# A change to a kernel

A Trainium2 kernel in raw Bass. Each change is traced through the code before it is run; then its result is given, and at the end why.

## The inputs

From the reference program:

~~~python
kernel_name = 'mk_decoder_postln_d1_seqx_r2_31b922'
~~~

The reference program's inputs, by name, type and shape:

~~~text
x: float32 [16, 224, 512]
ctx_2048: float32 [16, 750, 1024]
mask_BxS2_if0: int32 [16, 750]
L0_attn_norm_w: float32 [512]
L0_attn_in_proj_w: float32 [2048, 512]
L0_attn_conv_w: float32 [1024, 4]
L0_attn_conv_b: float32 [1024]
L0_attn_x_proj_w: float32 [64, 1024]
L0_attn_dt_proj_w: float32 [1024, 32]
L0_attn_dt_proj_b: float32 [1024]
L0_attn_A_log: float32 [1024, 16]
L0_attn_Dp: float32 [1024]
L0_attn_out_proj_w: float32 [512, 1024]
L0_xattn_W_in: float32 [512, 512]
L0_xattn_b_in: float32 [512]
L0_xattn_g_res: float32 [512]
L0_xattn_g_init: float32 [1024]
L0_ffn_Wr: float32 [512, 8]
L0_ffn_W1: float32 [8, 512, 2048]
L0_ffn_W2: float32 [8, 2048, 512]
~~~

## The kernel

This version passes the check below. Parts that the changes do not touch are left out, as marked.

~~~python
def build_decoder(nc, t):
    from contextlib import ExitStack
    import concourse.bass as bass
    from concourse import mybir
    fp32, fp32r, i32 = mybir.dt.float32, mybir.dt.float32r, mybir.dt.int32
    ALU, ACT, AX = mybir.AluOpType, mybir.ActivationFunctionType, mybir.AxisListType.X
    NB, L, D = t["x"].shape
    P = 128
    H = L // 2
    DC = D // P
    DI = t["w_out"].shape[0]
    KB = DI // P
    PAIRS = KB // 2
    NS = t["a_log"].shape[1] // KB
# ... lines 15 to 17 left out
    E, _, F = t["w1"].shape
    CAP = NB * L // E
    CM = CAP // H
    FK = F // P
    GF = 4
    NG = FK // GF
    ROW = D + 4
    QN = 4
# ... lines 26 to 35 left out
    LAST = NB - 1
    EXP_SET, LN_SET, SILU_SET = "natural_log_exp_and_others", "natural_log", "silu_and_others"
    ctx = ExitStack()
    with ctx:
        def sb(name, shape, dt=fp32):
            return ctx.enter_context(nc.sbuf_tensor(name, shape, dt))
        def sem(name):
            return ctx.enter_context(nc.semaphore(name))
# ... lines 44 to 62 left out
        ident, ones = const(P), const(P)
        before = const(H)
# ... lines 65 to 68 left out
        token0, s_iota = const(2 * NB).rearrange("p (b h) -> p b h", b=NB), const(2)
# ... lines 70 to 74 left out
        def part(n):
            at[0] += n
            return small[:, at[0] - n:at[0]]
# ... lines 78 to 80 left out
        norm_w, g_res = part(DC), part(DC)
        g_bc = sb("g_bc", [H, D])
        wr = sb("wr_sb", [P, DC, E])
# ... lines 84 to 92 stand in the diff
        lg = sb("lg", [H, 2, 2, E])
        rt = sb("rt", [H, 4, 2])
        slot_i = sb("slot_i", [H, 2], i32)
# ... lines 96 to 98 left out
        with nc.sbuf_tensor("arena", [P, size[0]], fp32) as arena:
            pass
        DIGITS = -(-PL // H) * NB * (L // 16 + 16)
        with nc.sbuf_tensor("up_to_rows", [P, plan["x_res"][0]], fp32), nc.sbuf_tensor("digits", [P, DIGITS], fp32) as digits:
# ... lines 103 to 112 left out
        gate = flat("gate").rearrange("p (w k l) -> p w k l", w=2, k=KB)
# ... lines 114 to 118 left out
        w_out = flat("w_out").rearrange("p (k d) -> p k d", k=KB)
# ... lines 120 to 124 left out
        hT = flat("hT").rearrange("p (h c l) -> p h c l", h=2, c=DC)
# ... lines 126 to 133 left out
        w1, w1_hi, w1_lo, w2, w2_hi, w2_lo = [[] for _ in range(6)]
        EARLY = 0
        NW = DC * GF * P
        for g in range(NG):
            with nc.sbuf_tensor(f"weights{g}", [P, 2 * NW], fp32) as as_loaded:
# ... lines 139 to 144 left out
        xe_hi, xe_lo = [moe(f"xe_{part}", DC * CAP).rearrange("p (c n) -> p c n", c=DC) for part in ("hi", "lo")]
        HR = 4
        h_hi, h_lo = [moe(f"hidden_{part}", HR * CAP).rearrange("p (f n) -> p f n", f=HR) for part in ("hi", "lo")]
        xrow = [moe(f"xrow{k}", CM * ROW).rearrange("p (m d) -> p m d", m=CM) for k in range(2)]
# ... lines 149 to 151 left out
        r32 = lambda ap: ap.bitcast(fp32r)
# ... lines 153 to 163 left out
        pl_w = arena[0:NB, plan["u"][0]:plan["u"][0] + PL]
        ring = ctx.enter_context(nc.psum_tensor("ring", [P, 2, 1024], fp32))
        yb = [ctx.enter_context(nc.psum_tensor(f"y{i}", [P, 512], fp32)) for i in range(2)]
# ... lines 167 to 172 stand in the diff
        out_rows = t["out"].rearrange("b l d -> (b l) d")
        s_cst, s_small, s_win, s_winz, s_wx, s_wrest, s_pl, s_bidx, s_digit, s_rows, s_prefill = map(sem, (
            "cst_loaded", "small_loaded", "w_in_loaded", "w_in_z_loaded", "w_x_loaded", "rest_loaded", "patch_lens_loaded", "numbers_ready",
            "digit_step", "masks_stored", "slots_prefilled"))
        s_pat, s_plstep, s_mask, s_wxi, s_wz, s_wxa, s_a0, s_aneg = map(sem, (
# ... lines 178 to 180 left out
        w_full = [sem(f"work_full{k}") for k in range(4)]
# ... lines 182 to 187 left out
        decay_ready, u_ready, scan_done, p_ready, pooled_ready, sum_done, y_done, skip_ready, multiplied, y_plain = map(sem, (
# ... lines 189 to 192 left out
        mv_step, n1_step, n2_step, normed, token_set, hx_ready, out0_ready, out0_stored = map(sem, (
            "moments_step", "norm1_step", "norm2_step", "rows_normalised", "token_set", "hx_ready", "out0_ready", "out0_stored"))
        rt_step, ex_ready, scattered = map(sem, ("router_step", "router_exp_ready", "rows_scattered"))
        row_loaded = [sem("row_loaded0"), sem("row_loaded1")]
        w_loaded = [sem(f"weights_loaded{g}") for g in range(NG)]
        w_hi, w1_split, w2_split = map(sem, ("weights_hi", "w1_split", "w2_split"))
        t_full, t_hi, t_split, h_full, hid_hi, hid_split, h_used, o_full, o_copied, b_full, o_free = map(sem, (
# ... lines 200 to 205 stand in the diff
                eng.wait_ge(s, value)
# ... lines 207 to 211 left out
        PE_AT = {"xi0.0": 0, "xi0.1": 0.01, "xi1.0": 0.02, "xi1.1": 1, "xi2.0": 1.01, "xi2.1": 1.02, "tx0": 4, "tx1": 4.01,
# ... lines 213 to 217 left out
        ACT_AT = {"norm2.0": 1, "tap0": 3, "drop0": 3.01, "norm2.1": 4, "tap1": 4.01, "tap2": 4.02, "tx0": 5, "tx1": 5.01,
                  "drop1": 6, "sq0": 7, "tap3": 8, "sq1": 9, "skip1": 9.01, "exp": 11, "silu": 11.01, "hx0": 12, "xp": 14,
                  "skip2": 15, "sp0": 16, "t0": 17, "sp1": 18, "z0": 19, "depool": 21, "z1": 23, "hx1": 23.01, "z2": 24,
                  "t1": 24.01, "sp2": 25, "skip3": 26, "z3": 27, "square": 27.01, "sp3": 28, "logs": 30, "skip0": 31}
        DVE_AT = {"norm21.0": 1, "norm21.1": 1.01, "norm21.2": 2, "conv0.1": 3, "conv0.2": 3.01, "conv0.3": 3.02,
# ... lines 223 to 229 left out
        POOL_AT = {"delta1": 4, "delta2": 4.01, "delta3": 12, "scatter": 24, "ctx": 30, "delta0": 32, "xn": 32.01}
        in_order = lambda names: {name: k for k, name in enumerate(names.split())}
        PE_FIRST = in_order("""xi0.0 xi0.1 xi1.0 xi1.1 xi2.0 xi2.1 xi3.0 xi3.1 counts z0.0 z0.1 xp dt0 dt1 dt2 dt3 ssq z1.0 z1.1 z2.0
                               z2.1 z3.0 z3.1 plain""")
# ... lines 234 to 245 stand in the diff
        AHEAD = {"ssq": 2, "xi0": 1, "xi1": 1, "xi2": 1, "xi3": 1, "xp": 1, "dt0": 1, "dt1": 1, "dt2": 1, "dt3": 1,
                 "z0": 1, "z1": 1, "z2": 1, "z3": 1,
                 "plug": -1, "out0": -1, "out1": -1, "t0": -1, "t1": -1, "xatt0": -1, "xatt1": -1,
                 "tx0": -2, "tx1": -2, "rt": -2, "rank": -2}
        FULL0, FIRST = 2, -2
        bank_of = {n: k for k, names in enumerate(BANKS) for n in names}
# ... lines 252 to 260 stand in the diff
        def job(step, name):
            k = bank_of[name]
            if isinstance(step, int):
                k = next(k for k in range(4) if name in jobs_of[step][k])
                return k, base_of[step][k] + jobs_of[step][k].index(name)
            m = len(BANKS[k])
            return k, step * m + (base_of[FULL0][k] + BANKS[k].index(name) - FULL0 * m)
# ... lines 268 to 305 left out
        def woven(side, main, scan, after=None):
# ... lines 307 to 316 left out
        def together(at, *parts):
            due = [next(part, None) for part in parts]
            while any(due):
                first = min((i for i, name in enumerate(due) if name), key=lambda i: at[due[i]])
                yield at[due[first]]
                due[first] = next(parts[first], None)
# ... lines 323 to 325 left out
        def _(sp):
# ... lines 327 to 397 left out
            def load_rows(e, par):
                sp.dma_start(xrow[par][0:H], xe_dram.rearrange("(e m q) d -> e q m d", q=H, m=CM)[e]
                             ).then_inc(row_loaded[par], 16)
# ... lines 401 to 412 left out
            sp.wait_ge(sum_done, NB * SLOTS)
            sp.wait_ge(out0_stored, NB * 32 - 32)
            for g in range(EARLY):
# ... lines 416 to 422 stand in the diff
            load_expert(1, 1)
# ... lines 424 to 430 left out
        def _(act):
# ... lines 432 to 454 left out
            def routed_rows(e, h):
# ... lines 456 to 459 left out
                nc.scalar.activation(v[:, 3:4], v[:, 2:3], ACT.Exp, scale=-0.5).then_inc(n2_step, 1)
                nc.scalar.activation(v[:, 4:5], v[:, 0:1], ACT.Copy, scale=-1.0).then_inc(n2_step, 1)
                act.wait_ge(n2_step, n + 3)
                nc.scalar.activation(v[:, 5:6], v[:, 4:5], ACT.Copy, scale=v[:, 3:4]).then_inc(n2_step, 1)
                nc.scalar.activation(v[:, 6:7], v[:, 1:2], ACT.Ln, scale=1.0 + 1e-5, bias=eps_sq[0:H]).then_inc(n2_step, 1)
# ... lines 465 to 472 stand in the diff
                v = ln[:, 2 + h]
                act.wait_ge(n2_step, e * 14 + (7 * h + 7))
                nc.scalar.activation(hx[0:H, h], r[0:H, h], ACT.Identity, scale=v[:, 7:8], bias=v[:, 8:9]).then_inc(out0_ready, 1)
                act.wait_ge(out0_ready, e * 2 + (h + 1))
                act.dma_start(out_rows[bass.ds(e * L + h * H, H), :], hx[0:H, h]).then_inc(out0_stored, 16)
# ... lines 478 to 505 left out
            def context_squares(e, j):
                if j == 0:
                    act.wait_ge(ctx_loaded, e * 16 + 16)
                for half in (1, 0):
                    nc.scalar.activation(ctxt[0:H, j, D:2 * D], ctxt[0:H, j, half * D:half * D + D], ACT.Square,
                                         accum_out=cs[:, j, half:half + 1]).then_inc(ctx_step, 1)
                    act.wait_ge(ctx_step, e * 11 + (4 * j + 2 - half))
                nc.scalar.activation(cs[:, j, 2:3], cs[:, j, 0:1], ACT.Identity, bias=cs[:, j, 1:2]).then_inc(ctx_step, 1)
                act.wait_ge(ctx_step, e * 11 + (4 * j + 3))
                nc.scalar.activation(cs[:, j, 3:4], cs[:, j, 2:3], ACT.Ln, scale=1.0 / DCTX, bias=eps[0:H]).then_inc(ctx_step, 1)
# ... lines 516 to 559 left out
            def z_copied(b, par, j):
                if j == 0 and stages(b)[3]:
                    k, n = job(b, "out1")
# ... lines 563 to 568 stand in the diff
                first = isinstance(b, int) and b == -1
                def weights():
                    yield "w_z"
# ... lines 572 to 582 stand in the diff
                        yield f"tx{h}"
                        rows_transposed(b, f"tx{h}", h)
                    yield "exp"
# ... lines 586 to 594 stand in the diff
                        yield f"tap{j}"
                        last_tap(b, par, j)
                def silus():
                    yield "silu"
                    gates(b, par)
                def channels():
# ... lines 601 to 604 left out
                def steps():
# ... lines 606 to 608 left out
                def gate_inputs():
# ... lines 610 to 612 left out
                def residuals():
# ... lines 614 to 616 left out
                def context():
# ... lines 618 to 629 stand in the diff
                    if scan and pro:
                        k, n = job(b, "z3")
                        act.wait_ge(w_full[k], n + 1)
                    nc.scalar.activation(squared(b), xT, ACT.Square).then_inc(sq_ready, 1)
                def skips():
# ... lines 635 to 637 left out
                def first_skip():
                    yield "skip0"
                    skip_columns(nxt, 1 - par, 0)
# ... lines 641 to 650 stand in the diff
                    if s - 2 in POOLED:
# ... lines 652 to 658 left out
                    for i in range(QN):
                        n = k * NS + q * QN + i
                        last = nc.scalar.activation(decays[s % 2][:, i * L:(i + 1) * L], delta[:, k, :], ACT.Exp,
                                                    scale=a_neg[:, n:n + 1])
                    last.then_inc(decay_ready, 1)
                woven(side(b, par), main, stages(b)[2])
# ... lines 665 to 674 stand in the diff
                act.wait_ge(me_step, e * (2 * CM) + (2 * m + 1))
                nc.scalar.activation(mln[:, 3:4], mln[:, 2:3], ACT.Exp, scale=-0.5).then_inc(me_step, 1)
            def copy_results(e):
                for c in (0, 2):
                    act.wait_ge(o_full, e * DC + (c + 1))
                    if c == 0 and (not isinstance(e, int) or e > 0):
                        act.wait_ge(b_full, e * CM)
                    nc.scalar.activation(oT[:, c, :], o_bank[c][:, 0:CAP], ACT.Copy).then_inc(o_copied, 1)
# ... lines 683 to 689 stand in the diff
                if later:
                    copy_results(e - 1)
                for f in range(FK):
# ... lines 693 to 699 left out
                    nc.scalar.activation(r32(h_hi[:, f % HR, :]), h_bank[f % 2][:, 0:CAP], ACT.Relu).then_inc(hid_hi, 1)
                    g = f // GF + 2
                    if f % GF in (1, 2) and not (last and g >= NG):
                        split_weights(e + g // NG, g % NG, f % GF - 1)
                    if later and 2 <= f < 2 + CM:
# ... lines 705 to 712 stand in the diff
            expert(0)
# ... lines 714 to 717 left out
            for m in range(CM):
# ... lines 719 to 724 stand in the diff
                pool.wait_ge(sp_ready, tt * 2 + (j // 2 + 1))
                nc.gpsimd.tensor_tensor(w1p[:, k], w1p[:, k], corr, ALU.subtract).then_inc(dl_step, 1)
# ... lines 727 to 733 left out
            def side(b, par):
                pre, pro, scan, epi, tail = stages(b)
# ... lines 736 to 743 left out
                def scatter():
                    yield "scatter"
                    pool.wait_ge(rt_step, e2 * 13 + 13)
                    job_copied(pool, b, "rank")
                    pool.wait_ge(normed, e2 * 2 + 2)
                    pool.wait_ge(token_set, e2 + 1)
                    apart(pool)
# ... lines 751 to 757 stand in the diff
                    pool.wait_ge(ctx_step, e * 11 + 8)
                    if isinstance(b, int) and b == 1:
                        pool.wait_ge(s_wrest, 16 * 6)
                    v = ctxt[0:H, :, 0:D]
                    nc.gpsimd.tensor_tensor(v, v, g_bc[:].unsqueeze(1).to_broadcast([H, 2, D]), ALU.mult).then_inc(ctx_ready, 1)
                def next_rows():
                    yield "xn"
                    pool.wait_ge(rinv_ready, b + 3)
                    if pro:
                        k, n = job(b, "z3")
# ... lines 768 to 774 stand in the diff
                    k, q = s // Q, s % Q
                    need(pool, sum_done, b * SLOTS + s - UB + 1)
                    if isinstance(b, int) and b == 0 and s == 0:
# ... lines 778 to 811 left out
        def _(dve):
# ... lines 813 to 855 left out
            def moments(e, k, h, step_of, name, piece):
                n = e * 8 + 2 * k
                yield f"{piece}.1"
                job_copied(dve, step_of, name)
                nc.vector.bn_stats(st[:], r[0:H, h]).then_inc(mv_step, 1)
                yield f"{piece}.2"
# ... lines 862 to 874 stand in the diff
                    dve.wait_ge(gate_ready, b + 1)
                v = gate[:, par, 2 * j:2 * j + 2, :]
                nc.vector.tensor_tensor(v, v, yb[j % 2][:, 0:2 * L].rearrange("p (k l) -> p k l", k=2), ALU.mult).then_inc(y_done, 1)
# ... lines 878 to 905 left out
            def best_expert(b, e2, n):
# ... lines 907 to 925 left out
                nc.vector.tensor_tensor(lg[:, 0], logits, best, ALU.subtract).then_inc(free, 1)
            def chance(e2, n):
                yield "chance.0"
                dve.wait_ge(ex_ready, e2 + 1)
# ... lines 930 to 937 stand in the diff
                both = lambda i: bank[0:H, i * 2 * E:(i + 1) * 2 * E].rearrange("p (h e) -> p h e", h=2)
                own, place = both(2), bank[0:H, 6 * E:6 * E + 4].rearrange("p (i h) -> p i h", i=2)
                nc.vector.tensor_tensor(own, onehot[:], both(0), ALU.mult).then_inc(rt_step, 1)
                nc.vector.tensor_copy(before_n[:], bank[0:H, 2 * E:3 * E]).then_inc(rt_step, 1)
                yield "slots.1"
                dve.wait_ge(rt_step, n + 9)
                nc.vector.tensor_reduce(place[:, 0], own, AX, ALU.add).then_inc(rt_step, 1)
                yield "slots.2"
                dve.wait_ge(rt_step, n + 11)
                nc.vector.tensor_scalar(place[:, 1], place[:, 0], float(CAP), NO_SLOT, ALU.is_ge, ALU.mult).then_inc(rt_step, 1)
                nc.vector.tensor_tensor(rt[:, 3, :], place[:, 0], rt[:, 1, :], ALU.add).then_inc(rt_step, 1)
                yield "slots.3"
                dve.wait_ge(rt_step, n + 13)
                nc.vector.tensor_tensor(slot_i[:], place[:, 1], rt[:, 3, :], ALU.add).then_inc(free, 1)
            def patches(b, e):
                bank, free = job_full(dve, b, "plug")
                dve.wait_ge(g_exp, e + 1)
                for c in range(2):
# ... lines 956 to 961 stand in the diff
                n = e2 * 13
                first = isinstance(b, int) and b == -1
                def last_gate():
                    yield "gate3"
                    gated(e, 1 - par, PAIRS - 1)
                def gates():
                    for j in range(PAIRS - 1):
                        yield f"gate{j}"
# ... lines 970 to 982 stand in the diff
                    yield from layer_norm2(b, e, 0)
# ... lines 984 to 990 left out
                def context_weights():
                    yield "w_xa"
                    dve.wait_ge(s_wrest, 16 * 6)
                    for c in range(DC):
                        nc.vector.tensor_scalar(w_xa[:, c, :], w_xa[:, c, :], g_res[:, c:c + 1], None, ALU.mult).then_inc(s_wxa, 1)
# ... lines 996 to 1003 stand in the diff
                    q = s % Q
# ... lines 1005 to 1021 left out
                woven(side(b, par), main, stages(b)[2], product)
# ... lines 1023 to 1043 stand in the diff
                    dve.wait_ge(o_full, e * DC + (c + 1))
                    if c == 1 and (not isinstance(e, int) or e > 0):
                        dve.wait_ge(b_full, e * CM)
                    nc.vector.tensor_copy(oT[:, c, :], o_bank[c][:, 0:CAP]).then_inc(o_copied, 1)
# ... lines 1048 to 1063 left out
            def expert(e, par, last=False):
# ... lines 1065 to 1067 left out
                for f in range(FK):
# ... lines 1069 to 1077 left out
                    g = f // GF + 2
                    if f % GF in (2, 3) and not (last and g >= NG):
# ... lines 1080 to 1087 stand in the diff
            expert(0, 0)
# ... lines 1089 to 1099 left out
        @block.tensor
# ... lines 1101 to 1108 stand in the diff
                bank, full = start_job(step, name)
                for c in range(DC):
                    last = nc.tensor.transpose(bank[:, c * H:(c + 1) * H], src[:, c * P:(c + 1) * P], ident[0:H, 0:H])
                last.then_inc(full, 1)
# ... lines 1113 to 1129 left out
            def dt_project(step, j):
                bank, full = start_job(step, f"dt{j}")
                job_copied(pe, step, "xp")
                for i in range(2):
# ... lines 1134 to 1152 stand in the diff
                if isinstance(b, int) and b == 1:
                    pe.wait_ge(s_wxa, DC)
                bank, full = start_job(b, f"xatt{h}")
# ... lines 1156 to 1164 left out
                for c in range(h + 1):
                    rows = H + (c == 0)
                    last = nc.tensor.matmul(o, decay[0:rows, c, h * H:(h + 1) * H], ctxt[0:rows, c, 0:D], start=False, stop=(c == h))
                last.then_inc(full, 1)
            def patches_to_here(b, e):
                bank, full = start_job(b, "plug")
                if e == 0:
                    pe.wait_ge(s_mask, 16)
                for c in range(2):
# ... lines 1174 to 1187 stand in the diff
                cols = bank[0:H, 0:3 * E].rearrange("p (i e) -> p i e", i=3)
                nc.tensor.matmul(cols, ident[0:H, 0:H], before_n[:].unsqueeze(1).to_broadcast([H, 3, E]), start=True, stop=False)
# ... lines 1190 to 1192 left out
            def channels(b, nxt, par):
                bank, full = start_job(b, "xp")
# ... lines 1195 to 1200 left out
                last.then_inc(full, 1)
            def squares(b):
                bank, full = start_job(b, "ssq")
                pe.wait_ge(sq_ready, b + 3)
# ... lines 1205 to 1210 stand in the diff
                def inputs():
                    for j in range(PAIRS):
                        yield from in_project(b, f"xi{j}", j, 0)
                def gate_inputs():
# ... lines 1215 to 1231 left out
                def steps():
                    yield "xp"
                    channels(b, nxt, par)
                    for j in range(PAIRS):
# ... lines 1236 to 1252 stand in the diff
                def context():
# ... lines 1254 to 1257 left out
                    for h in range(2):
                        yield from cross(b, h)
# ... lines 1260 to 1267 stand in the diff
                    k, q = s // Q, s % Q
# ... lines 1269 to 1318 left out
            def rows_back(e, m):
                if m == 0:
                    pe.wait_ge(o_copied, e * DC + DC)
                if m >= 2:
                    pe.wait_ge(o_free, e * CM + (m - 1))
                for c in range(DC):
# ... lines 1325 to 1337 stand in the diff
                for m in range(CM):
# ... lines 1339 to 1359 left out
def kernel(**inputs):
# ... lines 1361 to 1365 left out
    NB, L, D = g["x"].shape
    P, H, E, R = 128, L // 2, g["L0_ffn_Wr"].shape[1], g["L0_attn_dt_proj_w"].shape[1]
# ... lines 1368 to 1372 left out
    rows = np.arange(H)
# ... lines 1374 to 1411 left out
~~~

## The check

Each version is built for the chip and then run in the instruction-level simulator with its race detector on. The run must end, and the outputs must be finite and agree with the reference within bounds. A version can fail by a data race, a semaphore race, a deadlock, NaN or inf, wrong values, a read of memory that it has not written, or a refusal by the build. The simulator fills memory that was never written with NaN and refuses most reads of bytes that still belong to an earlier tile.

## Change 1, to the kernel above

~~~diff
--- before.py
+++ after.py
@@ -84,9 +84,11 @@
         rinv = sb("rinv", [P, 2, L])
         dbl = sb("dbl", [3 * R, L])
         x2e = sb("x2e", [H, 2, ROW])
+        x2e_last = sb("x2e_last", [H, 2, ROW])
         decay = sb("decay", [H + 1, 2, L])
         mask = sb("mask", [H, 2, NB])
         st = sb("st", [H, 6])
+        routed = lambda e2: x2e_last if e2 == LAST else x2e
         ln = sb("ln", [H, 4, 9])
         cs = sb("cs", [H, 2, 5])
         onehot = sb("onehot", [H, 2, E])
@@ -167,6 +169,7 @@
         wb = [ctx.enter_context(nc.psum_tensor(f"work{i}", [P, 512], fp32)) for i in range(2)]
         o_bank = [ring[:, 0, 0:512], ring[:, 0, 512:1024], ring[:, 1, 0:512], ring[:, 1, 512:1024]]
         job_bank, h_bank, t_bank = wb + yb, wb, yb
+        turned_in = lambda e, m: (t_bank + h_bank)[m] if isinstance(e, int) and e == 0 else t_bank[m % 2]
         bc_dram = dram("bc_rows", (2, 2 * NS, L))
         mask_dram = dram("mask_rows", (L, NB))
         xe_dram = dram("expert_rows", (E * CAP, ROW))
@@ -200,6 +203,8 @@
             "xeT_full", "xeT_hi", "xeT_split", "hidden_full", "hidden_hi", "hidden_split", "hidden_used", "o_full", "o_copied", "rows_back", "o_free"))
         mm_step, me_step, ids_ready = map(sem, ("moe_moments_step", "moe_rstd_step", "ids_ready"))
         out_scattered = [sem("out_scattered0"), sem("out_scattered1")]
+        last_clear = sem("last_rows_cleared")
+        first_rows = [sem(f"first_rows{m}") for m in range(CM)]
         wait_kept = sem("wait_kept")
         def need(eng, s, value):
             if not isinstance(value, int) or value > 0:
@@ -234,12 +239,25 @@
         ACT_FIRST = in_order("""w_z tap0 tap1 tap2 tap3 silu z0 square xp sp0 sp1 sp2 sp3 z1 logs skip0 z2 z3""")
         DVE_FIRST = in_order("""conv0.1 conv0.2 conv0.3 conv1.1 conv1.2 conv1.3 conv2.1 conv2.2 conv2.3 conv3.1
                                 conv3.2 conv3.3 counted corr0 corr1 corr2 corr3""")
-        PE_DRAIN = in_order("""out0.0 out0.1 tx0 plug out0.2 out0.3 out1.0 out1.1 out1.2 out1.3 tx1 rt t0 rank t1 xatt0.0 xatt0.1
-                               xatt0.2 xatt1.0 xatt1.1 xatt1.2""")
-        ACT_DRAIN = in_order("""norm2.0 drop0 tx0 norm2.1 drop1 sq0 sq1 depool tx1 hx0 t0 hx1 t1 exp""")
-        DVE_DRAIN = in_order("""norm21.0 gate3 norm21.1 norm21.2 res0.0 patches res0.1 res0.2 res1.0 res1.1 res1.2 best.0
-                                best.1 best.2 best.3 best.4 chance.0 chance.1 slots.0 slots.1 slots.2 slots.3 norm20.0 norm20.1
-                                norm20.2""")
+        PE_LAST = {"tx0": 4, "tx1": 4.01, "rt": 4.02, "out0.0": 6, "out0.1": 7, "out0.2": 7.01, "out0.3": 7.02, "out1.0": 7.03,
+                   "out1.1": 7.04, "out1.2": 9, "out1.3": 9.01, "t0": 11.5, "rank": 12.2, "t1": 14, "plug": 14.5, "xatt0.0": 17,
+                   "xatt0.1": 17.5, "xatt0.2": 18.5, "xatt1.0": 18.6, "xatt1.1": 19, "xatt1.2": 20, "last0.0": 24, "last1.0": 25,
+                   "last0.1": 26, "last1.1": 27, "last0.2": 29, "last1.2": 30, "next0": 30.01}
+        ACT_LAST = {"norm2.0": 1, "drop0": 3, "norm2.1": 4, "tx0": 5, "tx1": 5.01, "drop1": 6, "sq0": 7, "sq1": 9, "skip1": 9.01,
+                    "hx0": 10.5, "exp": 11, "silu": 11.01, "t0": 12, "hx1": 13, "t1": 14.5, "skip2": 15, "depool": 15.5,
+                    "next2.0": 22, "drop_next0": 23, "next2.1": 24, "drop_next1": 25, "skip3": 26, "sq_next0": 28, "sq_next1": 29}
+        DVE_LAST = {"norm21.0": 1, "norm21.1": 1.01, "norm21.2": 2, "gate3": 5, "best.0": 6, "best.1": 6.01, "best.2": 7, "best.3": 7.01, "best.4": 7.02, "res0.0": 9, "res0.1": 9.01,
+                    "res0.2": 9.02, "res1.0": 11, "res1.1": 11.01, "res1.2": 11.02, "chance.0": 12, "chance.1": 12.01, "gate0": 13,
+                    "slots.0": 13.01, "slots.1": 13.02, "slots.2": 14, "slots.3": 14.01, "patches": 17, "norm20.0": 20,
+                    "norm20.1": 20.01, "norm20.2": 20.02, "last1.0": 22, "last1.1": 22.01, "last1.2": 22.02, "gate1": 24, "gate2": 29}
+        POOL_LAST = {"delta1": 4, "delta2": 4.01, "ctx": 11, "delta3": 12, "scatter": 16}
+        PE_DRAIN = in_order("""plug out0.3 tx0 tx1 out1.3 rt t0 xatt0.0 rank t1 xatt0.1 xatt0.2 xatt1.0 xatt1.1 xatt1.2""")
+        ACT_DRAIN = in_order("""tx0 depool tx1 hx0 t0 hx1 exp t1 w1_hi""")
+        ACT_END = in_order("""norm2.0 drop0 w2_hi tx0 norm2.1 tx1 drop1 exp""")
+        DVE_DRAIN = in_order("""gate3 patches res0.0 res0.1 res0.2 res1.0 res1.1 res1.2 best.0 best.1 best.2 best.3 best.4
+                                chance.0 chance.1 slots.0 slots.1 slots.2 slots.3 norm20.0 norm20.1 norm20.2 w1_lo""")
+        DVE_END = in_order("""norm21.0 norm21.1 norm21.2 w2_lo best.0 best.1 best.2 best.3 best.4 slots.0 slots.1 slots.2 slots.3
+                              chance.0 chance.1""")
         POOL_DRAIN = in_order("""ctx scatter""")
         FIRST_PART = lambda at, job: at[job if job in at else job + ".0"]
         BANKS = tuple(tuple(sorted((j for j in JOB_BANK if JOB_BANK[j] == k), key=lambda j: FIRST_PART(PE_AT, j))) for k in range(4))
@@ -252,9 +270,9 @@
         jobs_of = {s: [[n for n in names if 0 <= s + AHEAD[n] < NB] for names in BANKS] for s in range(FIRST, NB + 2)}
         first_jobs = sorted(sum(jobs_of[-1], []), key=lambda j: FIRST_PART(PE_FIRST, j))
         jobs_of[-1] = [first_jobs[k::4] for k in range(4)]
-        for s in (NB, NB + 1):
-            last_jobs = sorted(sum(jobs_of[s], []), key=lambda j: FIRST_PART(PE_DRAIN, j))
-            jobs_of[s] = [last_jobs[k::4] for k in range(4)]
+        jobs_of[LAST] = [sorted(names, key=lambda j: FIRST_PART(PE_LAST, j)) for names in jobs_of[LAST]]
+        jobs_of[NB] = [["out0", "t0", "xatt0"], ["out1", "t1", "xatt1"], ["tx0", "plug", "rt"], ["tx1", "rank"]]
+        jobs_of[NB + 1] = [["rt"], ["rank"], ["tx1"], ["tx0"]]
         base_of = {FIRST: [0] * len(BANKS)}
         for s in range(FIRST, NB + 2):
             base_of[s + 1] = [n + len(names) for n, names in zip(base_of[s], jobs_of[s])]
@@ -416,7 +434,8 @@
                 load_weights(0, g)
             sp.wait_ge(scattered, NB * 32)
             sp.wait_ge(out0_stored, NB * 32)
-            load_rows(0, 0)
+            for m in range(CM):
+                sp.dma_start(xrow[0][0:H, m], xe_dram[m * H:(m + 1) * H]).then_inc(first_rows[m], 16)
             for g in range(EARLY, NG):
                 load_weights(0, g)
             load_rows(1, 1)
@@ -465,8 +484,11 @@
                 act.wait_ge(n2_step, n + 5)
                 nc.scalar.activation(v[:, 7:8], v[:, 6:7], ACT.Exp, scale=-0.5).then_inc(n2_step, 1)
                 if h == 0:
-                    need(act, scattered, e * 32)
-                nc.scalar.activation(x2e[:, h, 0:D], r[0:H, h], ACT.Identity, scale=v[:, 3:4], bias=v[:, 5:6]).then_inc(normed, 1)
+                    if e == LAST:
+                        act.wait_ge(last_clear, 1)
+                    else:
+                        need(act, scattered, e * 32)
+                nc.scalar.activation(routed(e)[:, h, 0:D], r[0:H, h], ACT.Identity, scale=v[:, 3:4], bias=v[:, 5:6]).then_inc(normed, 1)
                 act.wait_ge(n2_step, n + 6)
                 nc.scalar.activation(v[:, 8:9], v[:, 4:5], ACT.Copy, scale=v[:, 7:8]).then_inc(n2_step, 1)
             def dropped_rows(e, h):
@@ -563,6 +585,10 @@
                     act.wait_ge(w_full[k], n + 1)
                 bank, free = job_full(act, b, f"z{j}")
                 nc.scalar.activation(gate[:, 1 - par, 2 * j:2 * j + 2, :], bank[:, 0:2 * L], ACT.Copy).then_inc(free, 1)
+            def split_weights(e, g, k):
+                if k == 0:
+                    act.wait_ge(w_loaded[g], e * 32 + 32)
+                nc.scalar.activation(r32((w1_hi, w2_hi)[k][g]), (w1, w2)[k][g], ACT.Copy).then_inc(w_hi, 1)
             def side(b, par):
                 pre, pro, scan, epi, tail = stages(b)
                 nxt, e, e2 = b + 1, b - 1, b - 2
@@ -572,11 +598,11 @@
                     act.wait_ge(s_winz, 16 * DC)
                     for c in range(DC):
                         nc.scalar.activation(w_in[:, c, DI:2 * DI], w_in[:, c, DI:2 * DI], ACT.Copy, scale=norm_w[:, c:c + 1]).then_inc(s_wz, 1)
-                def rows():
+                def rows(name, e2):
                     for h in range(2):
-                        yield f"norm2.{h}"
+                        yield f"{name}{h}"
                         routed_rows(e2, h)
-                    nc.scalar.activation(x2e[:, :, D + 1], token0[0:H, bass.ds(e2, 1), :].rearrange("p o h -> p (o h)"), ACT.Copy
+                    nc.scalar.activation(routed(e2)[:, :, D + 1], token0[0:H, bass.ds(e2, 1), :].rearrange("p o h -> p (o h)"), ACT.Copy
                                          ).then_inc(token_set, 1)
                 def routing():
                     for h in range(2):
@@ -586,9 +612,9 @@
                     job_copied(act, b, "rt")
                     apart(act)
                     nc.scalar.activation(lg[:, 1], lg[:, 0], ACT.Exp).then_inc(ex_ready, 1)
-                def dropped():
+                def dropped(name, e2):
                     for h in range(2):
-                        yield f"drop{h}"
+                        yield f"{name}{h}"
                         dropped_rows(e2, h)
                 def taps():
                     for j in range(PAIRS):
@@ -618,12 +644,16 @@
                     for h in range(2):
                         yield f"t{h}"
                         rows_transposed(b, f"t{h}", h)
+                def context_rows(name, e):
+                    for j in range(2):
+                        yield f"{name}{j}"
+                        context_squares(e, j)
                 def depool():
-                    for j in range(2):
-                        yield f"sq{j}"
-                        context_squares(e, j)
                     yield "depool"
                     depool_weights(b, e)
+                def expert_weights():
+                    yield ("w1_hi", "w2_hi")[b - NB]
+                    split_weights(0, 0, b - NB)
                 def next_rows():
                     yield "square"
                     act.wait_ge(xT_loaded, (b + 2) * 16 + 16)
@@ -641,10 +671,13 @@
                 def logarithms():
                     yield "logs"
                     logs(b)
-                return together(ACT_FIRST if first else ACT_DRAIN if not scan and not pre else ACT_AT, *(part() for part, there in (
-                    (rows, tail), (routing, tail), (dropped, tail), (taps, pro), (silus, pro or scan), (channels, pro), (steps, pro),
-                    (gate_inputs, pro), (residuals, epi), (context, epi), (depool, epi), (next_rows, pre), (logarithms, pre or pro),
-                    (weights, first), (skips, scan), (first_skip, pro)) if there))
+                return together(ACT_FIRST if first else ACT_LAST if b == LAST else ACT_DRAIN if b == NB else ACT_END if b == NB + 1 else ACT_AT, *(part() for part, there in (
+                    (lambda: rows("norm2.", e2), tail and b != NB), (lambda: rows("next2.", e), b == LAST), (routing, tail),
+                    (lambda: dropped("drop", e2), tail and b != NB), (lambda: dropped("drop_next", e), b == LAST),
+                    (taps, pro), (silus, pro or scan), (channels, pro), (steps, pro), (gate_inputs, pro), (residuals, epi),
+                    (context, epi), (lambda: context_rows("sq", e), epi and b != NB), (lambda: context_rows("sq_next", b), b == LAST),
+                    (depool, epi), (next_rows, pre), (logarithms, pre or pro), (weights, first), (skips, scan), (first_skip, pro),
+                    (expert_weights, b >= NB)) if there))
             def body(b, par):
                 def main(s):
                     k, q = s // Q, s % Q
@@ -665,10 +698,6 @@
                 if isinstance(b, int) and b == 1:
                     act.wait_ge(s_prefill, 16)
             run_steps(act, body)
-            def split_weights(e, g, k):
-                if k == 0:
-                    act.wait_ge(w_loaded[g], e * 32 + 32)
-                nc.scalar.activation(r32((w1_hi, w2_hi)[k][g]), (w1, w2)[k][g], ACT.Copy).then_inc(w_hi, 1)
             def norm3(e, m):
                 act.wait_ge(mm_step, e * (3 * CM) + (3 * m + 2))
                 nc.scalar.activation(mln[:, 2:3], mln[:, 1:2], ACT.Ln, bias=eps[0:H]).then_inc(me_step, 1)
@@ -683,7 +712,7 @@
             def take_rows(e):
                 for m in range(CM):
                     act.wait_ge(t_full, e * CM + (m + 1))
-                    nc.scalar.activation(r32(xe_hi[:, :, m * H:(m + 1) * H]), t_bank[m % 2][:, 0:DC * H].rearrange("p (c n) -> p c n", c=DC),
+                    nc.scalar.activation(r32(xe_hi[:, :, m * H:(m + 1) * H]), turned_in(e, m)[:, 0:DC * H].rearrange("p (c n) -> p c n", c=DC),
                                          ACT.Copy).then_inc(t_hi, 1)
             def expert(e, last=False):
                 later = not isinstance(e, int) or e > 0
@@ -705,8 +734,6 @@
                         norm3(e - 1, f - 2)
                 if not last:
                     take_rows(e + 1)
-            for k in range(2):
-                split_weights(0, 0, k)
             take_rows(0)
             for k in range(2):
                 split_weights(0, 1, k)
@@ -719,6 +746,7 @@
                 norm3(E - 1, m)
         @block.gpsimd
         def _(pool):
+            nc.gpsimd.memset(x2e_last[:], 0.0).then_inc(last_clear, 1)
             def make_delta(tt, j, par):
                 n, k = tt * 12 + 3 * j, slice(2 * j, 2 * j + 2)
                 relu, corr = (delta[:, k], dx[:, k]) if j < PAIRS - 1 else (sp3[:, 0], sp3[:, 1])
@@ -751,7 +779,7 @@
                     for h in range(2):
                         nc.gpsimd.indirect_dma_start(
                             out=xe_dram, out_offset=bass.IndirectOffsetOnAxis(ap=slot_i[:, h:h + 1], axis=0),
-                            in_=x2e[:, h, :], in_offset=None, bounds_check=E * CAP - 1, oob_is_err=False,
+                            in_=routed(e2)[:, h, :], in_offset=None, bounds_check=E * CAP - 1, oob_is_err=False,
                         ).then_inc(scattered, 16)
                 def context():
                     yield "ctx"
@@ -768,7 +796,7 @@
                         pool.wait_ge(w_full[k], n + 1)
                         apart(pool)
                     nc.gpsimd.tensor_tensor(xn, xT, rinv[:, 1:2, :].to_broadcast([P, DC, L]), ALU.mult).then_inc(xn_ready, 1)
-                return together(POOL_DRAIN if not scan and not pre else POOL_AT, *(part() for part, there in (
+                return together(POOL_LAST if b == LAST else POOL_DRAIN if not scan and not pre else POOL_AT, *(part() for part, there in (
                     (late_steps, scan), (first_steps, pro), (scatter, tail), (context, epi), (next_rows, pre)) if there))
             def body(b, par):
                 def main(s):
@@ -862,13 +890,13 @@
                 dve.wait_ge(mv_step, n + 1)
                 apart(dve)
                 nc.vector.bn_aggr(ln[:, k, 0:2], st[:]).then_inc(mv_step, 1)
-            def layer_norm2(step_of, e, h):
-                yield f"norm2{h}.0"
+            def layer_norm2(step_of, e, h, piece="norm2"):
+                yield f"{piece}{h}.0"
                 bank, free = job_full(dve, step_of, f"xatt{h}")
                 dve.wait_ge(n1_step, e * 12 + (6 * h + 6))
                 dve.wait_ge(hx_ready, e * 2 + (1 + h))
                 nc.vector.scalar_tensor_tensor(r[0:H, h], r[0:H, h], ln[:, h, 7:8], bank[0:H, 0:D], ALU.mult, ALU.add).then_inc(free, 1)
-                yield from moments(e, 2 + h, h, step_of, f"xatt{h}", f"norm2{h}")
+                yield from moments(e, 2 + h, h, step_of, f"xatt{h}", f"{piece}{h}")
             def gated(b, par, j):
                 dve.wait_ge(sum_done, b * SLOTS + 2 * Q * (j + 1))
                 if j == 0:
@@ -930,8 +958,9 @@
                 nc.vector.tensor_reduce(rt[:, 2, :], lg[:, 1], AX, ALU.add).then_inc(rt_step, 1)
                 yield "chance.1"
                 dve.wait_ge(rt_step, n + 7)
-                need(dve, scattered, e2 * 32)
-                nc.vector.reciprocal(x2e[:, :, D], rt[:, 2, :]).then_inc(rt_step, 1)
+                if e2 < LAST:
+                    need(dve, scattered, e2 * 32)
+                nc.vector.reciprocal(routed(e2)[:, :, D], rt[:, 2, :]).then_inc(rt_step, 1)
             def slots_of(b, n):
                 yield "slots.0"
                 bank, free = job_full(dve, b, "rank")
@@ -956,6 +985,10 @@
                     last = nc.vector.scalar_tensor_tensor(decay[0:H, c], bank[0:H, 0:L], s_from[0:H, c:c + 1], decay[0:H, c],
                                                           ALU.is_ge, ALU.mult)
                 last.then_inc(free, 1)
+            def split_weights(e, g, k):
+                w, hi, lo, ready = ((w1[g], w1_hi[g], w1_lo[g], w1_split), (w2[g], w2_hi[g], w2_lo[g], w2_split))[k]
+                dve.wait_ge(w_hi, e * (2 * NG) + (2 * g + k + 1))
+                nc.vector.tensor_tensor(r32(lo), w, hi, ALU.subtract).then_inc(ready, 1)
             def side(b, par):
                 pre, pro, scan, epi, tail = stages(b)
                 e, e2 = b - 1, b - 2
@@ -970,13 +1003,21 @@
                         gated(b, par, j)
                 def rows():
                     yield from layer_norm2(b - 1, e2, 1)
+                def last_rows():
+                    yield from layer_norm2(b, e, 1, "last")
+                def expert_weights():
+                    yield ("w1_lo", "w2_lo")[b - NB]
+                    split_weights(0, 0, b - NB)
                 def convolutions():
                     for j in range(PAIRS):
                         yield from conv(b, par, j)
                 def routing():
                     yield from best_expert(b, e2, n)
-                    yield from chance(e2, n)
+                    if e2 < LAST:
+                        yield from chance(e2, n)
                     yield from slots_of(b, n)
+                    if e2 == LAST:
+                        yield from chance(e2, n)
                 def residuals():
                     for h in range(2):
                         yield from residual(b, e, h)
@@ -996,8 +1037,8 @@
                 def patched():
                     yield "patches"
                     patches(b, e)
-                return together(DVE_FIRST if first else DVE_DRAIN if not scan and not pre else DVE_AT, *(part() for part, there in (
-                    (last_gate, epi), (gates, scan), (rows, tail), (convolutions, pro), (routing, tail), (residuals, epi),
+                return together(DVE_FIRST if first else DVE_LAST if b == LAST else DVE_DRAIN if b == NB else DVE_END if b == NB + 1 else DVE_AT, *(part() for part, there in (
+                    (last_gate, epi), (gates, scan), (rows, tail and b != NB), (last_rows, b == LAST), (expert_weights, b >= NB), (convolutions, pro), (routing, tail), (residuals, epi),
                     (corrections, pro), (patched, epi), (all_masks, first), (context_weights, isinstance(b, int) and b == 0)) if there))
             def body(b, par):
                 def main(s):
@@ -1023,21 +1064,21 @@
                 if isinstance(b, int) and b == 1:
                     dve.wait_ge(s_prefill, 16)
             run_steps(dve, body)
-            def split_weights(e, g, k):
-                w, hi, lo, ready = ((w1[g], w1_hi[g], w1_lo[g], w1_split), (w2[g], w2_hi[g], w2_lo[g], w2_split))[k]
-                dve.wait_ge(w_hi, e * (2 * NG) + (2 * g + k + 1))
-                nc.vector.tensor_tensor(r32(lo), w, hi, ALU.subtract).then_inc(ready, 1)
             def take_rows(e, par):
                 if not isinstance(e, int) or e >= 2:
                     for k in range(2):
                         dve.wait_ge(out_scattered[k], e * (8 * CM) - 8 * CM)
                     apart(dve)
-                dve.wait_ge(row_loaded[par], (e - par) * 8 + 16)
+                if isinstance(e, int) and e == 0:
+                    for m in range(CM):
+                        dve.wait_ge(first_rows[m], 16)
+                else:
+                    dve.wait_ge(row_loaded[par], (e - par) * 8 + 16 * par)
                 nc.vector.tensor_copy(ids[:, par, :], xrow[par][0:H, :, D + 1]).then_inc(ids_ready, 1)
                 for m in range(CM):
                     dve.wait_ge(t_hi, e * CM + (m + 1))
                     cols = slice(m * H, (m + 1) * H)
-                    nc.vector.tensor_tensor(r32(xe_lo[:, :, cols]), t_bank[m % 2][:, 0:DC * H].rearrange("p (c n) -> p c n", c=DC),
+                    nc.vector.tensor_tensor(r32(xe_lo[:, :, cols]), turned_in(e, m)[:, 0:DC * H].rearrange("p (c n) -> p c n", c=DC),
                                             xe_hi[:, :, cols], ALU.subtract).then_inc(t_split, 1)
             def copy_results(e):
                 for c in (1, 3):
@@ -1080,8 +1121,6 @@
                         split_weights(e + g // NG, g % NG, f % GF - 2)
                 if not last:
                     take_rows(e + 1, 1 - par)
-            for k in range(2):
-                split_weights(0, 0, k)
             take_rows(0, 0)
             for k in range(2):
                 split_weights(0, 1, k)
@@ -1101,8 +1140,8 @@
         def _(pe):
             def start_job(step, name):
                 k, n = job(step, name)
-                if isinstance(step, int) and step == NB and k >= 2 and name == jobs_of[NB][k][0]:
-                    pe.wait_ge(y_done, NB * PAIRS)
+                if step == NB and k >= 2 and name == jobs_of[NB][k][0]:
+                    pe.wait_ge(y_done, NB * PAIRS - (k == 2))
                 need(pe, w_free[k], n)
                 return job_bank[k], w_full[k]
             def transposes(step, name, src):
@@ -1134,19 +1173,24 @@
                     o = (2 * j + i) * P
                     last = nc.tensor.matmul(bank[:, i * L:(i + 1) * L], w_dt[0:R + 1, o:o + P], dbl[0:R + 1, :], start=True, stop=True)
                 last.then_inc(full, 1)
-            def out_project(b, par, h):
-                yield f"out{h}.0"
-                if isinstance(b, int) and b == 1 and h == 0:
-                    pe.wait_ge(s_wrest, 16 * 6)
-                bank, full = start_job(b, f"out{h}")
-                for k in range(KB):
-                    if k == 0 or k == KB - 2:
-                        pe.wait_ge(y_done, b * PAIRS - (k == 0))
-                    last = nc.tensor.matmul(bank[0:H, 0:D], gate[:, 1 - par, k, h * H:(h + 1) * H], w_out[:, k, :],
-                                            start=(k == 0), stop=(k == KB - 1))
-                    if k % 2 and k < KB - 1:
-                        yield f"out{h}.{k // 2 + 1}"
-                last.then_inc(full, 1)
+            def out_project(step, par, h, pairs, name="out"):
+                for j in pairs:
+                    yield f"{name}{h}.{j}"
+                    if step == 1 and h == 0 and j == 0:
+                        pe.wait_ge(s_wrest, 16 * 6)
+                    if j == 0:
+                        start_job(step, f"out{h}")
+                    k, n = job(step, f"out{h}")
+                    bank, full = job_bank[k], w_full[k]
+                    if step == NB:
+                        pe.wait_ge(y_done, step * PAIRS - (PAIRS - 1 - j))
+                    elif j == 0 or j == PAIRS - 1:
+                        pe.wait_ge(y_done, step * PAIRS - (j == 0))
+                    for k in (2 * j, 2 * j + 1):
+                        last = nc.tensor.matmul(bank[0:H, 0:D], gate[:, 1 - par, k, h * H:(h + 1) * H], w_out[:, k, :],
+                                                start=(k == 0), stop=(k == KB - 1))
+                    if j == PAIRS - 1:
+                        last.then_inc(full, 1)
             def cross(b, h):
                 e = b - 1
                 yield f"xatt{h}.0"
@@ -1174,14 +1218,17 @@
                     last = nc.tensor.matmul(bank[0:H, 0:L], mask[:, c, e:e + 1].to_broadcast([H, H]), upto[0:H, c, :],
                                             start=(c == 0), stop=(c == 1))
                 last.then_inc(full, 1)
-            def logits(b):
-                bank, full = start_job(b, "rt")
-                for h in range(2):
+            def logits(b, halves):
+                if 0 in halves:
+                    start_job(b, "rt")
+                k, n = job(b, "rt")
+                for h in halves:
                     job_copied(pe, b, f"tx{h}")
                     for c in range(DC):
-                        last = nc.tensor.matmul(bank[0:H, h * E:(h + 1) * E], hT[:, h, c, :], wr[:, c, :],
+                        last = nc.tensor.matmul(job_bank[k][0:H, h * E:(h + 1) * E], hT[:, h, c, :], wr[:, c, :],
                                                 start=(c == 0), stop=(c == DC - 1))
-                last.then_inc(full, 1)
+                if 1 in halves:
+                    last.then_inc(w_full[k], 1)
             def ranks(b, e2):
                 bank, full = start_job(b, "rank")
                 pe.wait_ge(rt_step, e2 * 13 + 5)
@@ -1205,6 +1252,9 @@
                 for c in range(DC):
                     last = nc.tensor.matmul(bank[:, 0:L], ones, squared(b)[:, c, :], start=(c == 0), stop=(c == DC - 1))
                 last.then_inc(full, 1)
+            def rows_turned(step, e2, h):
+                pe.wait_ge(normed, e2 * 2 + (h + 1))
+                transposes(step, f"tx{h}", routed(e2)[:, h])
             def side(b, par):
                 pre, pro, scan, epi, tail = stages(b)
                 nxt, e, e2 = b + 1, b - 1, b - 2
@@ -1236,17 +1286,25 @@
                         yield f"dt{j}"
                         dt_project(b, j)
                 def routing():
-                    for h in range(2):
+                    for h in range(b == NB, 2):
                         yield f"tx{h}"
-                        pe.wait_ge(normed, e2 * 2 + (h + 1))
-                        transposes(b, f"tx{h}", x2e[:, h])
+                        rows_turned(b, e2, h)
+                        if e2 == LAST and h == 0:
+                            yield f"tx{h}"
+                            logits(b, (0,))
                     yield "rt"
-                    logits(b)
+                    logits(b, (1,) if e2 == LAST else (0, 1))
                     yield "rank"
                     ranks(b, e2)
+                def next_routing():
+                    yield "next0"
+                    rows_turned(NB, e, 0)
                 def outputs():
                     for h in range(2):
-                        yield from out_project(b, par, h)
+                        yield from out_project(b, par, h, range(PAIRS))
+                def last_outputs():
+                    for h in range(2):
+                        yield from out_project(b, par, h, (PAIRS - 1,))
                 def patches():
                     yield "plug"
                     patches_to_here(b, e)
@@ -1260,8 +1318,10 @@
                 def next_rows():
                     yield "ssq"
                     squares(b)
-                return together(PE_FIRST if pro and not scan else PE_DRAIN if not scan and not pre else PE_AT, *(part() for part, there in (
-                    (inputs, pro), (gate_inputs, pro), (steps, pro), (routing, tail), (outputs, epi), (patches, epi),
+                return together(PE_FIRST if pro and not scan else PE_LAST if b == LAST else PE_DRAIN if not scan and not pre else PE_AT, *(part() for part, there in (
+                    (inputs, pro), (gate_inputs, pro), (steps, pro), (routing, tail), (outputs, epi and b != NB), (last_outputs, b == NB),
+                    (lambda: out_project(NB, 1 - par, 0, range(PAIRS - 1), "last"), b == LAST),
+                    (lambda: out_project(NB, 1 - par, 1, range(PAIRS - 1), "last"), b == LAST), (next_routing, b == LAST), (patches, epi),
                     (context, epi), (next_rows, pre), (tokens, isinstance(b, int) and b == -1), (plain, isinstance(b, int) and b == -1)) if there))
             def body(b, par):
                 def main(s):
@@ -1325,13 +1385,16 @@
                     last = nc.tensor.transpose(t_bank[m % 2][0:H, c * P:(c + 1) * P], oT[:, c, m * H:(m + 1) * H], ident)
                 last.then_inc(b_full, 1)
             def take_row(e, par, m):
-                pe.wait_ge(row_loaded[par], (e - par) * 8 + 16)
-                if m >= 2:
+                if isinstance(e, int) and e == 0:
+                    pe.wait_ge(first_rows[m], 16)
+                else:
+                    pe.wait_ge(row_loaded[par], (e - par) * 8 + 16 * par)
+                if m >= 2 and (not isinstance(e, int) or e >= 1):
                     pe.wait_ge(t_split, e * CM + (m - 1))
                 elif not isinstance(e, int) or e >= 2:
                     pe.wait_ge(o_free, e * CM + (m + 3 - 2 * CM))
                 for c in range(DC):
-                    last = nc.tensor.transpose(t_bank[m % 2][:, c * H:(c + 1) * H], xrow[par][0:H, m, c * P:(c + 1) * P], ident[0:H, 0:H])
+                    last = nc.tensor.transpose(turned_in(e, m)[:, c * H:(c + 1) * H], xrow[par][0:H, m, c * P:(c + 1) * P], ident[0:H, 0:H])
                 last.then_inc(t_full, 1)
             def expert(e, par):
                 later = not isinstance(e, int) or e > 0
~~~

### Trace

1. Hunks in order.
- New SBUF tile `x2e_last` [H, 2, ROW], and `routed(e2)`, which picks it for `LAST`.
- `turned_in(e, m)`: for expert 0, row block m goes to `(t_bank + h_bank)[m]`, so `wb` banks are used as well as `yb`.
- Semaphores `last_clear` and `first_rows[m]`.
- New order tables `*_LAST`, `*_DRAIN`, `*_END`; new `jobs_of[LAST]`, `[NB]` and `[NB + 1]`.
- SP: `load_rows(0, 0)` becomes CM DMAs, each on its own semaphore.
- ACT: `routed_rows`, `rows`, `dropped` and `context_rows` are parametrised, some moved from step NB to LAST; `split_weights(0, 0, k)` moves into the steps NB and NB+1.
- Pool: a memset of `x2e_last`; the scatter source becomes `routed(e2)`.
- DVE: `chance` comes after `slots_of` when `e2 == LAST`; `last_rows`; `split_weights` moved; `take_rows` waits changed.
- PE: `out_project` is cut into pairs, `logits` into halves, the `next0` transpose comes early, and `take_row` waits change.

2. `x2e_last`: who writes it before the scatter and transposes read it? Pool issues `nc.gpsimd.memset(x2e_last[:], 0.0).then_inc(last_clear, 1)` first. ACT waits `act.wait_ge(last_clear, 1)` for h == 0, then writes columns 0..D-1; column D+1 is written under `token_set`, column D by the reciprocal. The remaining pad columns hold zeros. The DVE reciprocal waits on `ex_ready`, which ACT raises after its wait on the clear. Those writes therefore have defined predecessors.

3. `rows_turned(NB, e, 0)` on PE in step LAST waits `normed >= LAST*2 + 1`. ACT raises `normed` in `next2.0`, now also in step LAST. `rows("norm2.", e2)` is gated by `tail and b != NB`, so batch LAST-1 is normalised exactly once. In step LAST `norm2.` handles NB-3 and `next2.` handles LAST-1 = NB-2, and in NB+1 `norm2.` handles NB-1. PE's `e` in step LAST is NB-2, so its wait is on `normed >= (NB-2)*2 + 1`, not on LAST as stated at the start of this step. That count is met by `next2.0`, and `routed(NB-2)` is `x2e`, as ACT writes.

4. Job order for step NB: `[["out0","t0","xatt0"], ["out1","t1","xatt1"], ["tx0","plug","rt"], ["tx1","rank"]]`. `out0` begins during LAST as `last0.0`, through `start_job(NB, "out0")`, on bank 0 of the work banks. `start_job` guards banks 2 and 3 with `y_done`: `NB * PAIRS - (k == 2)`. `tx0` on `yb[0]` starts when all but the last product is done; with PAIRS products alternating `yb[j % 2]`, the last, j = 3, sits in `yb[1]`, so `yb[0]` is drained by then. This closes for PAIRS = 4, the number that the names `gate0..gate3` show.

5. `out_project(NB, ...)`: pair j waits `y_done >= NB*PAIRS - (3 - j)`. For j = 0 that is 4NB-3, reached by `gate0` of batch LAST, which is raised inside step LAST. For j = 3 it is 4NB, reached by `gate3` in step NB. PE_LAST places `last0.0` at 24, after DVE's `gate0` at 13. The counts agree.

6. `turned_in(0, m)`: with four row blocks, m = 2 and 3 go to `wb[0]` and `wb[1]`, with no `t_split` wait. Could a job still own those banks? Their last jobs are `rt` and `rank` of step NB+1. SP loads the rows only after `sp.wait_ge(scattered, NB * 32)`, and Pool's scatter passes `job_copied(pool, b, "rank")`. `rank`'s free is raised by DVE's `slot_i` write, which comes behind its reads of the `rt` bank, so both banks were read. PE's wait on `first_rows[m]` inherits that order.

7. `take_rows` and `row_loaded`: expert 0 no longer increments `row_loaded[0]`, and later waits are `(e - par) * 8 + 16 * par`. For e = 1, par = 1: 16, one load. For e = 2, par = 0: 16, now the first load on that semaphore. For e = 3, par = 1: 32. These are consistent.

8. The reordering of routing on DVE: do the `rt_step` counts still hold? The waits in the two generators use absolute numbers above `n = e2 * 13`. `chance` makes two increments: the `tensor_reduce` into `rt[:, 2, :]` and the reciprocal. `slots_of` makes five: `own`, `before_n`, `place[:, 0]`, `place[:, 1]` and `rt[:, 3, :]`. The stride of 13 per batch leaves 13 - 2 - 5 = 6 for everything else, that is `best_expert`.

9. This fits the old order: best gives 6; the reduce makes 7, matching `dve.wait_ge(rt_step, n + 7)`; the reciprocal makes 8; `own` makes 9, matching `dve.wait_ge(rt_step, n + 9)`; `before_n` 10; the reduce 11, matching `n + 11`; then 12 and 13, matching `n + 13`. Every constant of the unchanged kernel is accounted for, although the lines of `best_expert` are left out.

10. New order for `e2 == LAST`, step NB+1: best brings n + 6. `yield from slots_of(b, n)` runs first. `own` makes n + 7, `before_n` makes n + 8. Then `slots.1` executes `dve.wait_ge(rt_step, n + 9)`. `n` is passed unchanged, and the diff leaves the bodies' waits alone.

11. Can another increment supply the ninth? The two missing ones are those of `chance`, which follows in the same generator: `if e2 == LAST: yield from chance(e2, n)` after `slots_of`. `together` draws the next name only after the previous piece has run, so `chance.0` is emitted behind this wait on the same DVE stream. DVE_END also lists `slots.3` before `chance.0`. Even if some of the six belonged to another engine, the total before `chance` and the last three slot operations is 13 - 2 - 3 = 8. The wait can never be met.

12. What follows: DVE stops at `slots.1`. `slot_i` is not written, and the Pool's scatter never passes `rt_step >= LAST*13 + 13`. `scattered` stays below `NB * 32`, SP never loads expert 0's rows, and PE waits on `first_rows[0]`.

13. Other places, briefly. `split_weights(0, 0, k)` keeps its order: ACT raises `w_hi` to 1 in NB and 2 in NB+1, DVE waits 1 and 2. The `logits` halves use one `start_job` and one `full`. The chance reduce ahead of the slot writes touches `rt[:, 2]`, disjoint from `rt[:, 3]`. Growth of SBUF by one [H, 2, ROW] tile cannot be summed from the printed lines.

14. Weighing: the unreachable `n + 9` is certain on every schedule, and is met near the end of the decoder steps. Nothing earlier was found to race or to be refused by the build. The forecast is a hang, with DVE stuck at `slots.1` of the last batch.

Verdict before the run: it deadlocks (chance of passing: 4 in 100).

### Result

The version deadlocked.

~~~text
DeadlockException: Deadlock detected!
simulate(): machine quiescent with 55 timeline(s) still parked — deadlock:
  core 0 I-14030: parked on SemWait { wait: SyncWait { sync_type: semaphore, id: 169, ant_name: Some("router_step"), wait_mode: sem_ge_imm, wait_value: Some(204), wait_reg: None }, receive_overhead_ns: 7 }
  core 0 I-20419: parked on SemWait { wait: SyncWait { sync_type: semaphore, id: 198, ant_name: Some("first_rows0"), wait_mode: sem_ge_imm, wait_value: Some(16), wait_reg: None }, receive_overhead_ns: 29 }
[cut]
~~~

## Trying a fix

Step 10 found it: `router_step` 204 is 15 * 13 + 9, `slots.1` of batch 15; `first_rows0` 16 follows. Swapped halves need bases `n - 2` and `n + 5`. The swap also puts the `slot_i` write ahead of any `scattered` wait, so batch 14's scatter could still read it.

~~~diff
--- before.py
+++ after.py
@@ -978,4 +978,6 @@
                 yield "slots.3"
                 dve.wait_ge(rt_step, n + 13)
+                if b == NB + 1:
+                    dve.wait_ge(scattered, LAST * 32)
                 nc.vector.tensor_tensor(slot_i[:], place[:, 1], rt[:, 3, :], ALU.add).then_inc(free, 1)
             def patches(b, e):
@@ -1016,7 +1018,7 @@
                     if e2 < LAST:
                         yield from chance(e2, n)
-                    yield from slots_of(b, n)
+                    yield from slots_of(b, n - 2 if e2 == LAST else n)
                     if e2 == LAST:
-                        yield from chance(e2, n)
+                        yield from chance(e2, n + 5)
                 def residuals():
                     for h in range(2):
~~~

The last batch now waits for n + 7, n + 9 and n + 11 in `slots_of` and n + 12 in `chance`, each met by the increments ahead of it; the total stays 13. The wait for 480 on `scattered` needs only batches 0 to 14, so it closes no cycle. The expert stage never ran under the change, so a bank reuse through `turned_in` or a left-out wait on `row_loaded` could still fail. Chance of passing: 77 in 100.

The patched version passed the check.

The pass confirms the rebased counts and leaves `slots_of` ahead of `chance` for batch 15; the patched version was not run on a chip. The patch cures the deadlock. The added wait puts back an order that the kernel had before the change: the last `slot_i` write comes after batch 14's scatter. No run tested that wait alone. "The swap also puts" misplaces its origin: the `need` on `scattered` in `chance` fell to `if e2 < LAST`, and ACT's `need(act, scattered, e * 32)` in `routed_rows`, which reached DVE through `normed` and the logits, gave way to `last_clear` for that batch; restoring the order alone would bring neither back.

## Why change 1 failed

An absolute count needs its increments issued before the wait, or by something that the wait does not hold back; on one engine that means program order. Before the change `chance` ran first for every batch, and its `need(dve, scattered, e2 * 32)` also kept the later `slot_i` write behind the previous scatter. The Trainium skill's debugging page lists unsatisfiable semaphore waits as a cause of hangs, so a chip would hang too.

The trace in hindsight. The forecast was right, by the true cause. Steps 8 to 11 decided it; 13-2-5 = 6 and 13-2-3 = 8 recount, and the message's count confirms `n + 9`.

Step 10 is false in "the diff leaves the bodies' waits alone": `chance` had `need(dve, scattered, e2 * 32)` put under `if e2 < LAST`; the `rt_step` waits stayed. The loss for `slot_i` was therefore missed. Step 13 is false in "The chance reduce ahead of the slot writes": for the last batch it came behind them. Step 3's "`normed >= LAST*2 + 1`" is wrong and corrected there to `(NB-2)*2 + 1`.

Step 8 inferred `best_expert`'s share from the stride, its lines being left out; the parked wait agrees with that sum, though the message prints only the wait and not the value reached. The early transposes, split outputs and `turned_in` are not settled by the failing run, but they stand unchanged in the patched version, which passed.

To carry over. When a change reorders pieces that share a semaphore with absolute wait counts, recount every wait in the new order; when it drops a wait because one buffer was duplicated, check which other buffers, here `slot_i`, that wait also guarded.
